# A change to a kernel

A Trainium2 kernel in Tile. Each change is traced through the code before it is run; then its result is given, and at the end why.

## The inputs

From the reference program:

~~~python
kernel_name = 'mk_conv_seq_d2_conv_nhwc64_547b87'
~~~

The reference program's inputs, by name, type and shape:

~~~text
x: float32 [8, 32, 32, 64]
L0_conv_W_curv: float32 [64, 64]
L0_conv_b_curv: float32 [64]
L0_conv_fn_gamma: float32 [64]
L0_conv_fn_beta: float32 [64]
L0_conv_W_det: float32 [64, 64]
L0_conv_b_det: float32 [64]
L0_conv_dw1: float32 [3, 3, 1, 64]
L0_conv_dw2: float32 [3, 3, 1, 64]
L0_conv_bn_gamma: float32 [64]
L0_conv_bn_beta: float32 [64]
L0_conv_W_coeff: float32 [128, 4]
L0_conv_b_coeff: float32 [4]
L0_conv_generators: float32 [4, 64, 64]
L0_conv_W_geo: float32 [384, 64]
L0_conv_b_geo: float32 [64]
L0_conv_W_hol: float32 [3, 64]
L0_conv_b_hol: float32 [64]
L0_conv_W_gate: float32 [64, 64]
L0_conv_b_gate: float32 [64]
L0_conv_layer_scale: float32 [64]
L1_conv_W_curv: float32 [64, 64]
L1_conv_b_curv: float32 [64]
L1_conv_fn_gamma: float32 [64]
L1_conv_fn_beta: float32 [64]
L1_conv_W_det: float32 [64, 64]
L1_conv_b_det: float32 [64]
L1_conv_dw1: float32 [3, 3, 1, 64]
L1_conv_dw2: float32 [3, 3, 1, 64]
L1_conv_bn_gamma: float32 [64]
L1_conv_bn_beta: float32 [64]
L1_conv_W_coeff: float32 [128, 4]
L1_conv_b_coeff: float32 [4]
L1_conv_generators: float32 [4, 64, 64]
L1_conv_W_geo: float32 [384, 64]
L1_conv_b_geo: float32 [64]
L1_conv_W_hol: float32 [3, 64]
L1_conv_b_hol: float32 [64]
L1_conv_W_gate: float32 [64, 64]
L1_conv_b_gate: float32 [64]
L1_conv_layer_scale: float32 [64]
~~~

## The kernel

This version passes the check below. Parts that the changes do not touch are left out, as marked.

~~~python
from contextlib import ExitStack, contextmanager
from itertools import islice
import concourse.bass as bass
import concourse.tile as tile
from concourse import mybir
from concourse._compat import with_exitstack
F32 = mybir.dt.float32
AF = mybir.ActivationFunctionType
ALU = mybir.AluOpType
B, HH, WW, D = 8, 32, 32, 64
S = HH * WW
NB = B // 2
CH = 512
G = 4
SHIFTS = (1, 2, 4)
EPS = 1e-6
P = 128
NW = 341
O1, O2, O3, O4 = 1, 5, 21, 85
VP = NW + 4
VW = NW + 16
S_D, S_3, S_I, S_2, A_4, A_D, A_3, A_1 = 128, 136, 160, 161, 177, 289, 297, 337
N_S, N_A = A_4, NW - S_2
A_REST = NW - 64
G_3R, G_2, G_3, G_I, G_1, G_H, G_F = 0, 24, 40, 80, 81, 85, 213
G_SHORT = (G_2, G_H + 8, G_H + 16)
M_GEO, M_GEOR, M_GN, M_GT, M_END = 6, 12, 15, 19, 23
NRAW = M_END * 64 + 8
B_CURV, B_DET, B_R, B_GATE, B_GEO, B_G, B_END = 0, 1, 2, 5, 6, 10, 14
(V_BCURV, V_GAMMA, V_BETA, V_BDET, V_BR, V_BNG, V_BNB, V_BGEO, V_BHOL, V_BGATE, V_LS, V_WH0) = (
    0, 1, 2, 3, 4, 7, 8, 9, 10, 11, 12, 13)
V_DW1, V_DW2, V_END = 14, 23, 32
C_ID, C_CEN, C_SEL, C_MV, C_MC, C_IDH, C_END = 0, 128, 256, 768, 770, 772, 804
K_MV, K_MC, K_IDH, K_END = 256, 258, 260, 292
SMALL = 9
HURRY = (6, 7)
PAIRS = (1, 3, 5)
ORDER = """
load:0 words:0 prep:0 stat:0 norm:0 coef:0 geo:0 cv1:0 cv2:0 v0:0 u0:0 u1:0 u2:0 u3:0 tr0:0 v1:0 tr1:0 gram:0 addg:0 fin:0 load:1 stat:1 norm:1 coef:1 geo:1 v0:1 u0:1 u1:1 u2:1 tr0:1 v1:1 tr1:1 gram:1 addg:1 load:2 stat:2 norm:2 coef:2 geo:2 cv1:2 cv2:2 u3:1 fin:1 v0:2 u0:2 u1:2 u2:2 u3:2 tr0:2 v1:2 tr1:2 gram:2 addg:2 fin:2 load:3 stat:3 norm:3 coef:3 geo:3 v0:3 u0:3 u1:3 u2:3 tr0:3 v1:3 tr1:3 gram:3 addg:3 stat:4 norm:4 coef:4 geo:4 cv1:4 cv2:4 u3:3 fin:3 v0:4 u0:4 u1:4 u2:4 u3:4 tr0:4 v1:4 tr1:4 fin:4 stat:5 norm:5 coef:5 geo:5 v0:5 u0:5 u1:5 u2:5 tr0:5 v1:5 tr1:5 stat:6 norm:6 coef:6 geo:6 cv1:6 cv2:6 u3:5 fin:5 v0:6 u0:6 u1:6 u2:6 u3:6 tr0:6 v1:6 tr1:6 fin:6 stat:7 norm:7 coef:7 geo:7 cv1:7 cv2:7 v0:7 u0:7 u1:7 u2:7 u3:7 tr0:7 v1:7 tr1:7 fin:7
"""
class Plan:
    SIGNAL = 0.08
    TABLES = (AF.Tanh, AF.Sqrt)
    class Group:
        pass
    class Engine:
        def __init__(self, plan, name, real):
            self.plan, self.name, self.real = plan, name, real
        def __getattr__(self, op):
            def issue(*args, **kwargs):
                self.plan.add(self.name, op, getattr(self.real, op), args, kwargs)
            return issue
    def __init__(self, tc):
        self.tc = tc
        self.groups = []
        self.open, self.depth = None, 0
        self.access = {}
        self.tags = {}
        self.stage, self.stages = None, {None: []}
    def engine(self, name, real):
        return Plan.Engine(self, name, real)
    def tile(self, pool, shape, tag, name, bufs):
        t = pool.tile(shape, F32, tag=tag, name=name, bufs=bufs)
        self.tags[t.tensor.name] = (tag, bufs)
        return t
    @contextmanager
    def together(self):
        self.depth += 1
        if self.depth == 1:
            self.open = [None]
        yield
        self.depth -= 1
        if self.depth == 0:
            self.open = None
    @staticmethod
    def extent(ap):
# ... lines 77 to 83 left out
        row, col = divmod(ap.offset % dims[0][0], pitch)
        rows = row + 1 + sum(st * (c - 1) // pitch for st, c in dims[1:] if st % pitch == 0)
        span = sum(st * (c - 1) for st, c in dims[1:] if st % pitch)
        if col + span < pitch:
            cols = col + span + 1
        else:
            rows += (col + span) // pitch
            col, cols = 0, pitch
        p = ap.start_partition()
        return ap.tensor.name, p, p + ap.shape[0], row, rows, col, cols, n
    def add(self, engine, op, call, args, kwargs):
        aps = [a for a in list(args) + list(kwargs.values()) if isinstance(a, bass.AP)]
        outs = [args[0]] + [kwargs[k] for k in ("accum_out",) if k in kwargs]
        if self.open is not None and self.open[0] is not None:
            g = self.open[0]
        else:
# ... lines 100 to 102 left out
            g.index = len(self.groups)
            self.groups.append(g)
            self.stages.setdefault(self.stage, []).append(g)
            if self.open is not None:
                self.open[0] = g
        assert g.engine == engine
        g.calls.append((op, call, args, kwargs))
        for a in aps:
            write = any(a is o for o in outs)
            name, *box, _ = self.extent(a)
            seen = self.access.setdefault(name, [])
            if name in self.tags and not seen:
                g.opens.append(name)
            bank = a.space == bass.MemoryType.PSUM
            for i, (h, other, w) in enumerate(seen):
                if h is g:
                    continue
                touch = (write or w) and all(
                    box[d] < other[d + 1] and other[d] < box[d + 1] for d in range(0, 6, 2)
                )
                if touch or (bank and h.engine != engine) or (i == 0 and name in self.tags):
                    (g.order if h.engine == engine and not h.dma and not g.dma else g.after).add(h)
            seen.append((g, box, write))
    def cost(self, g):
        total = transfer = 0.0
        free, begin = {}, -0.03
        for op, _, args, kwargs in g.calls:
            aps = [a for a in list(args) + list(kwargs.values()) if isinstance(a, bass.AP)]
            n = max(self.extent(a)[7] for a in aps)
            if g.dma:
                total += 1.2 if g.engine == "pool" else 0.65
                _, p0, p1, *_, n = self.extent(args[0])
                transfer += (p1 - p0) * n * 4 / (150e3 if "accum_op" in kwargs else 180e3)
            elif g.engine == "pe":
                _, p0, p1, *_, n = self.extent(args[0])
                _, k0, k1, *_ = self.extent(args[1])
                rows = range(k0 // 32, (k1 + 31) // 32) if k1 - k0 <= 64 else range(4)
                cols = range(p0 // 32, (p1 + 31) // 32) if p1 - p0 <= 64 else range(4)
                tiles = [(r, c) for r in rows for c in cols]
                begin = max([begin + (0.055 if k1 - k0 <= 32 else 0.03)] + [free.get(t, 0.0) for t in tiles])
                k = max(k1 - k0, p1 - p0)
# ... lines 144 to 147 left out
            elif g.engine == "dve":
                moving = [a for a in aps if self.extent(a)[7] > 1]
                if op == "reciprocal":
                    total += 0.1 + n * 6.5e-3
                elif len(moving) < 3 and all(a.space != bass.MemoryType.PSUM for a in moving):
                    total += 0.14 + n * 0.52e-3
                else:
                    total += 0.1 + n * 1.055e-3
            elif g.engine == "act":
                total += 0.2 + n * 0.833e-3
                g.table = args[2] if op == "activation" and args[2] in self.TABLES else None
            else:
                total += 0.1 + n * (0.5e-3 if op == "memset" else 2.3e-3)
        return total, transfer
    def schedule(self):
# ... lines 163 to 171 left out
        assert len(sequence) == len(self.groups), "the list leaves something out"
        waiting, free, users, of = {}, {}, {}, {}
        for i, g in enumerate(sequence):
            g.place, g.left = i, len(g.after) + len(g.order)
            for name in g.opens:
                tag, bufs = self.tags[name]
                waiting.setdefault(tag, []).append(name)
                free.setdefault(tag, [0.0] * bufs)
        for name in self.tags:
# ... lines 181 to 187 left out
        while ready:
            best = None
            for g in ready:
# ... lines 191 to 195 left out
                for name in g.opens:
                    tag = self.tags[name][0]
                    k = need.get(tag, 0)
                    if waiting[tag][k] != name or k >= len(free[tag]):
                        t = None
                        break
# ... lines 202 to 234 left out
    def issue(self):
        self.schedule()
        for g in sorted(self.groups, key=lambda g: (g.start, g.place)):
            for _, call, args, kwargs in g.calls:
                self.tc.keep_in_program_order(call(*args, **kwargs))
@with_exitstack
def conv_seq_kernel(ctx: ExitStack, tc: tile.TileContext, x, consts, packs, vecs, whols, bcoefs, out):
    nc = tc.nc
    plan = Plan(tc)
# ... lines 244 to 247 left out
    keep = ctx.enter_context(tc.tile_pool(name="keep", bufs=1))
    lay = ctx.enter_context(tc.tile_pool(name="lay", bufs=2))
    work = ctx.enter_context(tc.tile_pool(name="work", bufs=2))
    dram = ctx.enter_context(tc.tile_pool(name="dram", bufs=2, space=bass.MemoryType.DRAM))
    ps = ctx.enter_context(tc.tile_pool(name="ps", bufs=8, space=bass.MemoryType.PSUM))
    counter = [0]
    def name(s):
        counter[0] += 1
        return f"{s}_{counter[0]}"
    def bank(s="ps"):
        return plan.tile(ps, [P, CH], "ps", name(s), 8)
    def small(s):
        return plan.tile(work, [P, CH], "small", name(s), SMALL)
    def wide(s):
        return plan.tile(work, [P, G, CH], "wide", name(s), 4)
    cst = keep.tile([P, K_END], F32, tag="cst", name="cst")
    sp.dma_start(cst[:, 0:256], consts[:, 0:256])
    ident = cst[:, C_ID : C_ID + 128]
    eps_t = keep.tile([P, 1], F32, tag="eps", name="eps_t")
    dve.memset(eps_t, EPS)
    mv = keep.tile([P, 2, 2, 32], F32, tag="mv", name="mv")
    dve.memset(mv, 0.0)
    sel = keep.tile([P, 2, 128], F32, tag="sel", name="sel")
    idh = keep.tile([P, 64], F32, tag="idh", name="idh")
# ... lines 272 to 274 left out
    cen = keep.tile([P, 64], F32, tag="cen", name="cen")
# ... lines 276 to 278 left out
    idq = keep.tile([P, 32], F32, tag="idq", name="idq")
# ... lines 280 to 282 left out
    perm = keep.tile([P, 128], F32, tag="perm", name="perm")
    dve.memset(perm, 0.0)
    for to, of, n in (
        (0, G_H, 8), (S_3 - S_D, G_3 + 16, 24), (S_I - S_D, G_I, 1), (S_2 - S_D, G_2, 16),
        (A_D - A_REST + 64, G_H, 8), (A_3 - A_REST + 64, G_3, 40), (A_1 - A_REST + 64, G_1, 4),
    ):
        act.copy(perm[:, to : to + n], ident[:, of - G_2 : of - G_2 + n])
    X = keep.tile([P, NB * S], F32, tag="X", name="X")
    XNs = [keep.tile([P, HH + 2, WW + 2], F32, tag=f"XN{i}", name=f"XN{i}") for i in range(3)]
    Y4 = keep.tile([P, 4, 18, WW + 2], F32, tag="Y4", name="Y4")
    pool.memset(Y4, 0.0)
    Y1 = keep.tile([P, HH + 2, WW + 2], F32, tag="Y1", name="Y1")
# ... lines 295 to 299 left out
    def cols(q, c):
        return X[:, q * S + c * CH : q * S + (c + 1) * CH]
    def rows(t, c):
        return t[:, 1 + c * 16 : 17 + c * 16, 1 : WW + 1]
    def img(ap):
        return ap.rearrange("p (r w) -> p r w", w=WW)
    xr = x.rearrange("(h c p n) d -> c p h n d", h=2, c=2 * NB, p=P)
    outr = out.rearrange("(h c p n) d -> c p h (n d)", h=2, c=2 * NB, p=P)
    def load_chunk(q, c):
        xin = plan.tile(work, [P, 4, 2, 64], "small", name("xin"), SMALL)
        for h in range(2):
            (act if h and q == 0 else sp).dma_start(xin[:, :, h, :], xr[2 * q + c, :, h ^ c])
        pt = bank()
        for n in range(4):
            pe.transpose(pt[:, n * 128 : (n + 1) * 128], xin[:, n].rearrange("p h d -> p (h d)"), ident)
        act.copy(cols(q, c).rearrange("p (t n) -> p n t", n=4), pt.rearrange("p (n t) -> p n t", n=4))
    def store_chunk(q, c):
        pt = bank()
        xv = cols(q, c).rearrange("p (t n) -> p n t", n=4)
        for n in range(4):
            pe.transpose(pt[:, n * 128 : (n + 1) * 128], xv[:, n, :], ident)
        yo = plan.tile(work, [P, 2, 256], "small", name("yo"), SMALL)
        act.copy(yo.rearrange("p h (n d) -> p h n d", n=4), pt.rearrange("p (n h d) -> p h n d", n=4, h=2))
        for h in range(2):
            sp.dma_start(outr[2 * q + c][:, h], yo[:, h ^ c])
    class Layer:
        pass
    def letters_of(li):
        L = Layer()
        L.raw = wide(f"raw{li}").rearrange("p g n -> p (g n)")[:, 0:NRAW]
# ... lines 330 to 333 left out
        L.bd = lay.tile([P, B_END, 64], F32, tag="bd", name=f"bd{li}")
# ... lines 335 to 337 left out
        L.gw = lay.tile([P, G, 64], F32, tag="gw", name=f"gw{li}")
        dve.tensor_scalar_mul(L.gw, ga, -0.1)
        return L
    def prepare(L, li):
        side = sp if li else act
        raw, bd, gw = L.raw, L.bd, L.gw
        vec = lay.tile([P, V_END], F32, tag="vec", name=f"vec{li}")
# ... lines 345 to 349 left out
        bco = lay.tile([P, 1], F32, tag="bco", name=f"bco{li}")
# ... lines 351 to 356 left out
        geo = m[:, M_GEO : M_GEO + 6].rearrange("p (s t) d -> p t s d", t=2)
# ... lines 358 to 376 left out
        co = lay.tile([P, 2, 2, 32], F32, tag="co", name=f"co{li}")
# ... lines 378 to 384 left out
        br = lay.tile([P, 3], F32, tag="br", name=f"br{li}")
        tt(br, vec[:, V_BR : V_BR + 3], vec[:, V_BDET : V_BDET + 1].to_broadcast([P, 3]), ALU.add)
        dw2 = lay.tile([P, 9], F32, tag="dw2", name=f"dw2_{li}")
        dve.tensor_scalar_mul(dw2, vec[:, V_DW2 : V_DW2 + 9], vec[:, V_BNG : V_BNG + 1])
        dwx = lay.tile([P, 9], F32, tag="dwx", name=f"dwx{li}")
        for i in range(4):
            act.copy(dwx[i * 32 : i * 32 + 32], dw2[(i ^ 1) * 32 : (i ^ 1) * 32 + 32])
        taps = lay.tile([P, 3, 9, 32], F32, tag="taps", name=f"taps{li}")
        for i, w in enumerate((vec[:, V_DW1 : V_DW1 + 9], dw2, dwx)):
            tt(taps[:, i], w.unsqueeze(2).to_broadcast([P, 9, 32]), idq.unsqueeze(1).to_broadcast([P, 9, 32]), ALU.mult)
        lsh = lay.tile([P, 2], F32, tag="lsh", name=f"lsh{li}")
        dve.tensor_scalar_mul(lsh[:, 0:1], vec[:, V_LS : V_LS + 1], 0.5)
        dve.tensor_scalar_mul(lsh[:, 1:2], vec[:, V_BGATE : V_BGATE + 1], 0.5)
        hbc = lay.tile([P, 1], F32, tag="hbc", name=f"hbc{li}")
        tt(hbc, vec[:, V_BHOL : V_BHOL + 1], vec[:, V_BGEO : V_BGEO + 1], ALU.add)
        tt(hbc, hbc, vec[:, V_WH0 : V_WH0 + 1], ALU.add)
        wh2 = lay.tile([P, 3, 2, 64], F32, tag="wh2", name=f"wh2_{li}")
# ... lines 402 to 405 left out
        L.vec, L.wh, L.bco, L.co, L.hbc, L.br = vec, wh2, bco, co, hbc, br
        L.taps, L.lsh, L.dw2 = taps, lsh, dw2
        return L
    def v1(L, i):
        return L.vec[:, i : i + 1]
    def halves(specs):
        with plan.together():
            for h in range(2):
                for o, wt, mov, flip, start, stop in specs:
                    r = slice(h * 64, (h + 1) * 64)
                    t = (h ^ flip) * 64
                    pe.matmul(o[t : t + 64], wt[r], mov[r], start=start, stop=stop)
    def pairs_of_letters(L):
        gw, bd = L.gw, L.bd
        w2 = plan.tile(lay, [P, 24, 64], "w2", name("w2"), 1)
# ... lines 421 to 427 left out
        L.w2 = w2
        L.gram = plan.tile(lay, [P, NW + G_SHORT[2]], "gram", name("gram"), 1)
        L.parts = {}
    def gram(L, quarter):
        gw, bd, w2 = L.gw, L.bd, L.w2
        W = plan.tile(work, [P, 8, VP], "v", name("W"), 2)
        def js(jh):
            j0 = jh * 32 + quarter * 8
            return slice(j0, j0 + 8)
        def product(lefts, rights):
# ... lines 438 to 454 left out
            return [p[:, 0 : n * half] for p in pws]
        def place(at, words):
            act.copy(W[:, :, at : at + words.shape[1]], words.rearrange("p w j -> p j w"))
        letters = [bd[:, B_G + a] for a in range(G)]
# ... lines 459 to 486 left out
        L.parts[quarter] = pq = [bank("pq"), bank("pq")]
# ... lines 488 to 494 left out
    def add_gram(L, quarter):
        g0, g1, g2 = G_SHORT
        for pq, m, n, f in ((0, P, NW, 0), (1, g1 - g0, g2, NW)):
            to, part = L.gram[0:m, f : f + n], L.parts[quarter][pq][0:m, 0:n]
            if quarter == 0:
                dve.tensor_copy(to, part)
            else:
                dve.tensor_add(to, to, part)
    def traces_of_words(L):
        g0, g1, g2 = G_SHORT
        m = g1 - g0
        first, short = L.gram[:, 0:NW], L.gram[0:m, NW : NW + g2]
        T = lay.tile([P, N_S + N_A], F32, tag="T", name=name("T"))
        Tr = lay.tile([P, 16 + N_S], F32, tag="Tr", name=name("Tr"))
# ... lines 509 to 530 left out
        for d in range(1, 8):
            o = G_H + 16 * (8 - d)
            act.copy(back[:, d - 1, 0 : 16 - d], first[:, o + d : o + 16])
            act.copy(back[:, d - 1, 16 - d : 16], first[:, o : o + d])
        back = back.rearrange("p d x -> p (d x)")
        act.mul(T[:, 0:16], first[:, G_F : G_F + 16], 2.0)
        tt(T[:, 16:S_D], first[:, G_F + 16 : NW], back, ALU.add)
        tt(T[:, a0 + A_4 : a0 + A_D], back, first[:, G_F + 16 : NW], ALU.subtract)
        act.copy(T[0:16, N_S : a0 + A_4], t[0:16, N_S : a0 + A_4])
        act.copy(T[0:16, a0 + A_D :], t[0:16, a0 + A_D :])
        pt = bank()
        pe.transpose(pt[0:16, 0:128], T[:, N_S : a0 + A_4], ident)
        act.copy(T[0:16, a0 + A_4 : a0 + A_D], pt[0:16, 16:128])
        pe.transpose(pt[0:49, 128:256], T[:, S_D:N_S], ident)
        act.copy(Tr[0:49, 16 : 16 + S_D], pt[0:49, 128:256])
        pt = bank()
        pe.matmul(pt[64:128, 0:128], T[:, a0 + A_REST :], ident, start=True, stop=True)
        act.copy(Tr[64:128, 13:141], pt[64:128, 0:128])
        dve.memset(Tr[64:76], 0.0)
        pt = bank()
        with plan.together():
            for to, of, n in ((0, S_D, 49), (64, a0 + A_D, 52)):
                pe.matmul(pt[to : to + 64, 0:n], perm[0:m, to : to + 64], t[:, of : of + n], start=True, stop=True)
        for to, n, at in ((0, 49, 16 + S_D), (64, 52, 141)):
            act.copy(Tr[to : to + 64, at : at + n], pt[to : to + 64, 0:n])
        L.T, L.Tr = T, Tr
    class Unit:
        R = None
        @property
        def L(self):
            return Ls[self.n // NB]
    def statistics(U):
        L, q, XN = U.L, U.q, U.XN
        xs = [cols(q, c) for c in range(2)]
        U.xs = [xs[0], exchanged(xs[1], "xf")]
        st = bank("st")
        pc, px = [bank(), bank()], [bank(), bank()]
        halves([(pc[c], L.bd[:, B_CURV], xs[c], c, True, True) for c in range(2)])
        halves([(px[c], cen, xs[c], c, True, True) for c in range(2)])
        U.cv, sqs, t2s = [], [], []
        for c in range(2):
            U.cv.append(small("cv"))
            act.activation(U.cv[c], pc[c], AF.Tanh, bias=v1(L, V_BCURV))
            sqs.append(small("sq"))
            act.activation(sqs[c], px[c], AF.Square)
            act.copy(rows(XN, c), img(px[c]))
            t2s.append(small("t2"))
            act.activation(t2s[c], U.cv[c], AF.Square)
        for j, squares in enumerate((sqs, t2s)):
            with plan.together():
                for c in range(2):
                    for i in range(4):
# ... lines 583 to 586 left out
        U.st = st
    def normalise(U):
        L, XN, st = U.L, U.XN, U.st
        dev = small("dev")
        act.activation(dev[:, 0:256], st[:, 0:256], AF.Sqrt, bias=eps_t)
        rden = plan.tile(work, [P, 128], "rden", name("rden"), 1)
        dve.scalar_tensor_tensor(rden, dev[:, 128:256], 1.0, dev[:, 0:128], ALU.add, ALU.mult)
        dve.reciprocal(rden, rden)
        pr = [bank() for i in range(4)]
        with plan.together():
            for c in range(2):
                for i in range(4):
                    r = slice(32 * i, 32 * i + 32)
                    pe.matmul(pr[i][:, c * 128 : (c + 1) * 128], sel[r, c], rden[r], start=True, stop=True)
        for i in range(4):
            xn = XN[:, 1 : HH + 1].rearrange("p (c i r) w -> p i c r w", c=2, i=4)[:, i, :, :, 1 : WW + 1]
            dve.tensor_mul(xn, xn, pr[i][:, 0:256].rearrange("p (c r w) -> p c r w", c=2, w=WW))
        for c in range(2):
            xn = rows(XN, c)
            act.activation(xn, xn, AF.Identity, bias=v1(L, V_BETA), scale=v1(L, V_GAMMA))
    def coefficients(U, c, f):
        cb = plan.tile(work, [P, G, CH], "cb", name("cb"), 4)
        for h in range(2):
            sp.dma_start(cb[h * 64 : (h + 1) * 64], U.cd[h ^ f, :, c * CH : (c + 1) * CH].partition_broadcast(64))
        return cb
    def coefficients_of(U):
        L, q, XN = U.L, U.q, U.XN
        xn = [rows(XN, c) for c in range(2)]
        pd = [bank(), bank()]
        halves([(pd[c], L.bd[:, B_DET], xn[c], c, True, True) for c in range(2)])
        det, sq = [], []
        for c in range(2):
            det.append(small("det"))
            act.activation(det[c], pd[c], AF.Identity, bias=v1(L, V_BDET))
            sq.append(wide("sq"))
            act.activation(sq[c][:, 3], pd[c], AF.Square, bias=v1(L, V_BDET))
        p8 = bank()
        with plan.together():
            for j, rows8 in enumerate((det, U.cv)):
                for i in range(4):
# ... lines 627 to 629 left out
                    )
        c8 = small("c8")
        act.activation(c8[:, 0:256], p8[:, 0:256], AF.Tanh, bias=L.bco)
        cd = plan.tile(dram, [2, G, S + 8], "cd", name("cd"), 4)
        cf = cd.rearrange("h g s -> (h g) s")
        for i in range(4):
            sp.dma_start(cf[:, i * 256 : (i + 1) * 256], c8[32 * i : 32 * i + 8, 0:256])
        sp.dma_start(cf[:, S : S + 8], c8[0:8, 0:8])
        ct = plan.tile(work, [P, 8, 11], "ct", name("ct"), 1)
        sp.dma_start(ct, bass.AP(tensor=cf.tensor, offset=cf.offset, ap=[[8, P], [S + 8, 8], [1, 11]]))
        U.cd = cd
        U.cb = [coefficients(U, 0, 0), coefficients(U, 1, 0)]
        ce = plan.tile(work, [P, 11, 2, 6], "cj", name("cj"), 2)
        turned = ct.rearrange("p (h g) j -> p j h g", h=2)
        act.copy(ce[:, :, :, 0:4], turned)
        act.copy(ce[:, :, :, 4:6], turned[:, :, :, 0:2])
        U.ce = ce
        U.sq = sq
    def features(U):
        L, XN, sq = U.L, U.XN, U.sq
        xn = [rows(XN, c) for c in range(2)]
        for i in range(3):
            pr = [bank(), bank()]
            halves([(pr[c], L.bd[:, B_R + i], xn[c], c, True, True) for c in range(2)])
            for c in range(2):
                act.activation(sq[c][:, i], pr[c], AF.Square, bias=L.br[:, i : i + 1])
        pg = [bank(), bank()]
        for i in range(4):
            halves([(pg[c], L.bd[:, B_GEO + i], sq[c][:, i], c, i == 0, i == 3) for c in range(2)])
        U.geo = []
        for c in range(2):
            geo = plan.tile(work, [P, CH], "GEO", name("GEO"), 4)
            act.copy(geo, pg[c])
            U.geo.append(geo)
    def tap(t, i):
        return t[:, i // 3 : i // 3 + HH, i % 3 : i % 3 + WW]
    def inner(t):
        return t[:, 1 : HH + 1, 1 : WW + 1]
    TURN = (0, 2, 1, 3)
    def convolve_on_vector(U):
        act.mul(inner(Y1), tap(U.XN, 0), v1(U.L, V_DW1))
        for i in range(1, 9):
            dve.scalar_tensor_tensor(inner(Y1), tap(U.XN, i), v1(U.L, V_DW1 + i), inner(Y1), ALU.mult, ALU.add)
    def convolve_again_on_vector(U):
        xn = inner(U.XN)
        act.activation(xn, xn, AF.Identity, bias=v1(U.L, V_BNB), scale=-1.0)
        for i in range(9):
            dve.scalar_tensor_tensor(xn, tap(Y1, i), U.L.dw2[:, i : i + 1], xn, ALU.mult, ALU.add)
    def shifted(i, k):
        return 16 * k + i // 3, 16 * k + i // 3 + 16, i % 3, i % 3 + WW
    def convolve_once(U):
        if U.n in PAIRS:
            return
        if U.n - 1 not in PAIRS:
            convolve_on_vector(U)
            return
        pair = (units[U.n - 1], U)
        py = [bank("py") for k in range(4)]
        for part in range(3):
            with plan.together():
                for i in range(3 * part, 3 * part + 3):
                    for r in range(4):
                        p = slice(32 * r, 32 * r + 32)
                        for k in range(4):
                            o = (r + TURN[k]) % 4 * 32
                            y0, y1, x0, x1 = shifted(i, k % 2)
                            V = pair[k // 2]
                            pe.matmul(
                                py[k][o : o + 32], V.L.taps[p, 0, i], V.XN[p, y0:y1, x0:x1],
                                start=(i == 0), stop=(i == 8),
                            )
        for k in range(4):
            act.copy(Y4[:, k, 1:17, 1 : WW + 1], img(py[k]))
            row, of = (17, slice(0, WW)) if k % 2 == 0 else (0, slice(CH - WW, CH))
            for h in range(2):
                act.copy(Y4[h * 64 : (h + 1) * 64, k, row, 1 : WW + 1], py[k ^ 1][(1 - h) * 64 : (2 - h) * 64, of])
    def convolve_again(U):
        if U.n in PAIRS:
            return
        if U.n - 1 not in PAIRS:
            convolve_again_on_vector(U)
            return
        pair = (units[U.n - 1], U)
        py = [bank("py") for k in range(4)]
        for part in range(3):
            with plan.together():
                for i in range(3 * part, 3 * part + 3):
                    for r in range(4):
# ... lines 718 to 725 left out
        for k in range(4):
            V = pair[k // 2]
            xn = rows(V.XN, k % 2)
            dve.scalar_tensor_tensor(xn, img(py[k]), v1(V.L, V_BNB), xn, ALU.add, ALU.subtract)
    def exchanged(src, s):
        t = small(s)
        d = t if len(src.shape) == 2 else img(t)
        for h in range(2):
            act.copy(d[h * 64 : (h + 1) * 64], src[(1 - h) * 64 : (2 - h) * 64])
        return t
    def spread(cb, xk):
        u = wide("u")
        if len(xk.shape) == 2:
            dve.tensor_mul(u, cb, xk.unsqueeze(1).to_broadcast([P, G, CH]))
        else:
            dve.tensor_mul(
                u.rearrange("p g (r w) -> p g r w", w=WW),
                cb.rearrange("p g (r w) -> p g r w", w=WW),
                xk.unsqueeze(1).to_broadcast([P, G, CH // WW, WW]),
            )
        return u
    def apply(L, us, more=()):
        pa = [bank(), bank()]
        with plan.together():
            for g in range(G):
                halves([(pa[c], L.bd[:, B_G + g], us[c][:, g], c, g == 0, g == G - 1 and not more) for c in range(2)])
            for i, pair in enumerate(more):
                halves([(pa[c], idh, pair[c], c, False, i == len(more) - 1) for c in range(2)])
        return pa
    def word_coefficients(U, b):
        tt = dve.tensor_tensor
        c0, c1 = U.ce[:, 0:10, b], U.ce[:, 1:11, b]
        def of_pairs(s, left, right, op):
            t = plan.tile(work, [P, 10, 24], s, name(s), 1)
            tt(
                t.rearrange("p j (a b) -> p j a b", b=4),
                left.unsqueeze(3).to_broadcast([P, 10, 6, 4]),
                right,
                op,
            )
            return t
        def along(t):
            return t[:, :, 0:4].unsqueeze(2).to_broadcast([P, 10, 6, 4])
        ut = of_pairs("ut", c1, along(c0), ALU.mult)
        un = of_pairs("un", c0, along(c1), ALU.mult)
        u1 = of_pairs("u1", c0, c1.unsqueeze(3).to_broadcast([P, 10, 6, 4]), ALU.add)
        near, far = slice(0, 8), slice(2, 10)
        def ahead(t, d0, d1, step, n):
            s = t[:, :, d0 * step : d0 * step + n]
            ap = [list(x) for x in s.ap]
            return bass.AP(tensor=s.tensor, offset=s.offset, ap=[ap[0], ap[1], [step, d1 - d0], [1, n]])
        def here(t, nd):
            return t[:, :, 0:16].unsqueeze(2).to_broadcast([P, 8, nd, 16])
        def block(t, at, nd):
            return t[:, 0:8, at : at + 16 * nd].rearrange("p j (d x) -> p j d x", x=16)
        v = plan.tile(work, [P, 8, VP], "v", name("v"), 2)
        pv = plan.tile(work, [P, 4, VW], "pv", name("pv"), 2)
        scr = pv.rearrange("p j w -> p (j w)")[:, 0:1024].rearrange("p (j x) -> p j x", j=8)
        tt(block(v, 0, 9), here(ut[:, near], 9), ahead(un[:, far], 0, 9, 1, 16), ALU.mult)
        pool.memset(v[:, :, S_I:S_2], 1.0)
        tt(block(scr, 0, 8), ahead(ut[:, near], 1, 9, 1, 16), here(un[:, far], 8), ALU.mult)
        tt(v[:, :, A_4:A_3], v[:, :, 16:S_3], scr[:, :, 0:120], ALU.subtract)
        tt(v[:, :, 16:S_3], v[:, :, 16:S_3], scr[:, :, 0:120], ALU.add)
        fwd, rev = block(v, A_3, 3), block(scr, 0, 2)
        tmp, tmr = block(scr, 32, 3), block(scr, 32, 2)
        tt(fwd, here(u1[:, near], 3), ahead(ut[:, far], 0, 3, 4, 16), ALU.mult)
        tt(tmp, here(un[:, near], 3), ahead(u1[:, far], 0, 3, 4, 16), ALU.mult)
        tt(fwd, fwd, tmp, ALU.add)
        tt(rev, ahead(u1[:, near], 1, 3, 4, 16), here(ut[:, far], 2), ALU.mult)
        tt(tmr, ahead(un[:, near], 1, 3, 4, 16), here(u1[:, far], 2), ALU.mult)
        tt(rev, rev, tmr, ALU.add)
        pairs = v[:, :, A_3 + 16 : A_1]
        tt(v[:, :, S_3:S_I], pairs, scr[:, :, 0:24], ALU.subtract)
        tt(pairs, pairs, scr[:, :, 0:24], ALU.add)
        tt(v[:, :, A_1:NW], u1[:, near, 0:16:4], u1[:, far, 0:16:4], ALU.add)
        v2 = v[:, :, S_2:A_4]
        tt(
            scr[:, :, 0:16].rearrange("p j (a b) -> p j a b", a=4),
            u1[:, near, 0:16].rearrange("p j (a b) -> p j a b", a=4),
            u1[:, far, 0:16:4].unsqueeze(2).to_broadcast([P, 8, 4, 4]),
            ALU.mult,
        )
        tt(v2, un[:, near, 0:16], un[:, far, 0:16], ALU.add)
        tt(v2, v2, scr[:, :, 0:16], ALU.add)
        tt(pv[:, :, 0:16], un[:, 0:4, 0:16], un[:, 4:8, 0:16], ALU.add)
        for a, z, a_from in ((0, 112, 1), (112, P - 1, 113), (P - 1, P, 0)):
            sp.dma_start(pv[a:z, :, 16:VW], v[a_from : a_from + z - a, 0:4, 0:NW])
        pool.dma_start(pv[:, :, 16:VW], v[:, 0:4, 0:NW], accum_op=ALU.add)
        return v, pv
    def correlate(U, v, pv):
        pc = [bank("pc"), bank("pc")]
        for to, m0, f, n in ((pc[0][:, 0:N_S], 0, 16, N_S), (pc[0][:, N_S : N_S + N_A], S_2, 16 + S_2, N_A)):
            with plan.together():
                for j in range(4):
                    pe.matmul(to, v[:, 4 + j, m0 : m0 + 128], pv[:, j, f : f + n], start=(j == 0), stop=(j == 3))
        n = 16 + N_S
        with plan.together():
            for j in range(4):
                for t, m0, f in ((0, S_D, 0), (64, A_REST, VW - n)):
                    pe.matmul(
                        pc[1][t : t + 64, 0:n], v[:, 4 + j, m0 : m0 + 64], pv[:, j, f : f + n], start=(j == 0), stop=(j == 3)
                    )
        return pc
    def contract(U, b, pc):
        if U.R is None:
            U.R = plan.tile(work, [P, 3, 2], "R", name("R"), 2)
            U.R2 = plan.tile(work, [P, 2], "R2", name("R2"), 2)
        T, Tr, R, R2 = U.L.T, U.L.Tr, U.R, U.R2
        dump = small("dump")
        bs, i, n = slice(b, b + 1), S_I - S_D, 16 + N_S
        stt = dve.scalar_tensor_tensor
        stt(dump[:, 0 : N_S + N_A], pc[0][:, 0 : N_S + N_A], 1.0, T, ALU.mult, ALU.mult, accum_out=R[:, 0, bs])
        stt(dump[:, 0:n], pc[1][:, 0:n], 1.0, Tr, ALU.mult, ALU.mult, accum_out=R[:, 1, bs])
        stt(
            dump[i : i + 1, 0:16], pc[1][i : i + 1, 0:16], 1.0, Tr[i : i + 1, 16 + S_2 : n], ALU.mult, ALU.mult,
            accum_out=R2[i : i + 1, bs],
        )
        act.activation(R[:, 2, bs], pc[0][:, S_I:S_2], AF.Copy, scale=T[:, S_I:S_2])
        act.activation(
            R[0:64, 2, bs], pc[1][0:64, 16 + S_I : 16 + S_2], AF.Identity, bias=R[0:64, 2, bs], scale=Tr[0:64, 16 + S_I : 16 + S_2]
        )
    def hol_bias(U):
        L, R, R2, i = U.L, U.R, U.R2, S_I - S_D
        dve.tensor_add(R[i : i + 1, 2], R[i : i + 1, 2], R[i : i + 1, 1])
        ph = bank()
        o = ph[:, 0:2]
        with plan.together():
            pe.matmul(o, L.wh[:, 2], R[:, 0], start=True, stop=False)
            pe.matmul(o, L.wh[:, 2], R[:, 1], start=False, stop=False)
            pe.matmul(o, L.wh[:, 1], R[:, 2], start=False, stop=False)
            pe.matmul(o, L.wh[i : i + 1, 0], R2[i : i + 1], start=False, stop=True)
        hb = plan.tile(work, [P, 2], "hb", name("hb"), 2)
        act.activation(hb[0:64], ph[0:64, 0:2], AF.Identity, bias=L.hbc[0:64])
        for i in range(2):
            act.activation(hb[64:128, i : i + 1], ph[64:128, 1 - i : 2 - i], AF.Identity, bias=L.hbc[64:128])
        return hb
    def add_later(to, of):
        pool.dma_start(to, of, accum_op=ALU.add)
    def start_skip(U):
        U.pa = apply(U.L, [spread(U.cb[c], U.xs[c]) for c in range(2)])
    def second_skip(U):
        turned = plan.tile(work, [P, G, CH], "cb", name("cb"), 4)
        for h in range(2):
            act.copy(turned[h * 64 : (h + 1) * 64], U.cb[1][(1 - h) * 64 : (2 - h) * 64])
        cbs = [U.cb[0], turned]
        us = []
        for c in range(2):
            us.append(spread(cbs[c], U.pa[c]))
            y1 = small("y1")
            act.mul(y1, U.pa[c], -0.3)
            pool.dma_start(cols(U.q, c), y1, accum_op=ALU.add)
        U.pa = apply(U.L, us)
    def third_skip(U):
        us = []
        for c in range(2):
            u = wide("u")
            dve.scalar_tensor_tensor(
                u, U.pa[c].unsqueeze(1).to_broadcast([P, G, CH]), -0.001, U.cb[c], ALU.mult, ALU.mult
            )
            us.append(u)
            y2 = small("y2")
            act.mul(y2, U.pa[c], 0.03)
            x = cols(U.q, c)
            if c == 0:
                pool.dma_start(x, y2, accum_op=ALU.add)
            else:
                for h in range(2):
                    pool.dma_start(x[h * 64 : (h + 1) * 64], y2[(1 - h) * 64 : (2 - h) * 64], accum_op=ALU.add)
        pa = apply(U.L, us)
        for c in range(2):
            x = cols(U.q, c)
            if U.n in HURRY:
                dve.tensor_add(x, x, pa[c])
            else:
                y3 = small("y3")
                act.copy(y3, pa[c])
                add_later(x, y3)
    def traces(U, b, vp):
        contract(U, b, correlate(U, *vp))
    def stream(U):
        cx = [rows(U.XN, c) for c in range(2)]
        us = [spread(U.cb[c], cx[c]) for c in range(2)]
        for c in range(2):
            dve.tensor_add(img(U.geo[c]), img(U.geo[c]), cx[c])
        pa = apply(U.L, us, more=(U.geo,) if U.n in HURRY else ())
        U.stream = [small("stream"), small("stream")]
        for c in range(2):
            act.copy(U.stream[c], pa[c])
            if U.n not in HURRY:
                add_later(U.stream[c], U.geo[c])
    def finish(U):
        L = U.L
        hb = hol_bias(U)
        for c in range(2):
            act.activation(U.stream[c], U.stream[c], AF.Identity, bias=hb[:, c : c + 1])
        pg = [bank(), bank()]
        end = U.n == 2 * NB - 1
        halves([(pg[c], L.bd[:, B_GATE], U.stream[c], 0 if end else c, True, True) for c in range(2)])
        for c in range(2):
            gate = small("gate")
            act.activation(gate, pg[c], AF.Tanh, bias=L.lsh[:, 1:2], scale=0.5)
            if c and not end:
                gate = exchanged(gate, "gx")
            x = cols(U.q, c)
            if U.n in HURRY:
                dve.scalar_tensor_tensor(gate, gate, 1.0, U.stream[c], ALU.add, ALU.mult)
                dve.scalar_tensor_tensor(x, gate, L.lsh[:, 0:1], x, ALU.mult, ALU.add)
            else:
                act.mul(U.stream[c], U.stream[c], L.lsh[:, 0:1])
                dve.scalar_tensor_tensor(gate, gate, 1.0, U.stream[c], ALU.add, ALU.mult)
                add_later(x, gate)
        if U.last:
            for c in range(2):
                store_chunk(U.q, c)
    units = []
    for n in range(2 * NB):
        U = Unit()
        U.n, U.q, U.last, U.XN = n, n % NB, n >= NB, XNs[n % 3]
        units.append(U)
    Ls = [None, None]
    def load(U):
        if not U.last:
            if U.n == 0:
                Ls[0] = letters_of(0)
            load_chunk(U.q, 0)
            load_chunk(U.q, 1)
            if U.n == 0:
                sp.dma_start(cst[:, 256:K_END], consts[:, C_MV:C_END])
                sp.dma_start(sel.rearrange("p c n -> p (c n)"), consts[:, C_SEL : C_SEL + 256])
                for i in range(2):
                    for c in range(2):
                        dve.tensor_copy(mv[:, i, c, c : c + 8 : 4], cst[:, K_MV + 2 * i : K_MV + 2 * i + 2])
                prepare(Ls[0], 0)
    def prepare_next(U):
        if U.n == 0:
            Ls[1] = letters_of(1)
            prepare(Ls[1], 1)
    def gram_of_next(U):
        if U.n < 4:
            if U.n == 0:
                pairs_of_letters(Ls[1])
            gram(Ls[1], U.n)
    def add_gram_of_next(U):
        if U.n < 4:
            add_gram(Ls[1], U.n)
        if U.n == 3:
            traces_of_words(Ls[1])
    def first_words(U):
        if U.n == 0:
            pairs_of_letters(Ls[0])
            for quarter in range(4):
                gram(Ls[0], quarter)
                add_gram(Ls[0], quarter)
            traces_of_words(Ls[0])
    def first_v(U):
        U.v0 = word_coefficients(U, 0)
    def second_v(U):
        U.v1 = word_coefficients(U, 1)
    def first_traces(U):
        traces(U, 0, U.v0)
    def second_traces(U):
        traces(U, 1, U.v1)
    stages = dict(
        load=load,
        words=first_words,
        prep=prepare_next,
        stat=statistics,
        norm=normalise,
        coef=coefficients_of,
        geo=features,
        cv1=convolve_once,
        cv2=convolve_again,
        v0=first_v,
        u0=start_skip,
        u1=second_skip,
        u2=third_skip,
        u3=stream,
        tr0=first_traces,
        v1=second_v,
        tr1=second_traces,
        gram=gram_of_next,
        addg=add_gram_of_next,
        fin=finish,
    )
    late = ("u3", "fin")
    def record(U, names):
        for stage in names:
            plan.stage = f"{stage}:{U.n}"
            stages[stage](U)
    for U in units:
        for stage in stages:
            if U.n not in PAIRS or stage not in late:
                record(U, [stage])
            if stage == "cv2" and U.n - 1 in PAIRS:
                record(units[U.n - 1], late)
    plan.issue()
# ... lines 1022 to 1036 left out
def _layer(np, inputs, li):
    w = {k[len(f"L{li}_conv_") :]: np.asarray(v) for k, v in inputs.items() if k.startswith(f"L{li}_conv_")}
    geo = w["W_geo"].reshape(6, 64, 64)
    mats = [w["W_curv"], w["W_det"]] + [np.roll(w["W_det"], s, axis=1) for s in SHIFTS] + [w["W_gate"]]
    mats += list(geo) + [np.roll(geo[2 * i + 1], s, axis=0) for i, s in enumerate(SHIFTS)]
    mats += list(w["generators"]) + [g.T for g in w["generators"]]
    mats += [w["W_coeff"][:64], w["W_coeff"][64:]]
# ... lines 1044 to 1054 left out
def kernel(**inputs):
# ... lines 1056 to 1059 left out
    from concourse.bass_utils import run_bass_kernel_spmd as _run
    nc = _bacc.Bacc("TRN2", target_bir_lowering=False, num_devices=1)
    arrays = {}
    def given(name, a):
        a = _np.ascontiguousarray(a)
        arrays[name] = a
        return nc.dram_tensor(name, a.shape, _mybir.dt.from_np(a.dtype), kind="ExternalInput").ap()
# ... lines 1067 to 1070 left out
    out = nc.dram_tensor("out_0", (B * S, D), _mybir.dt.float32, kind="ExternalOutput").ap()
    with _tile.TileContext(nc) as tc:
        conv_seq_kernel(tc, x, consts, *args, out)
    r = _run(nc, [arrays], core_ids=[0])
    return _np.asarray(r.results[0]["out_0"]).reshape(B, HH, WW, D)
~~~

## The check

Each version is built for the chip and then run in the instruction-level simulator with its race detector on. The run must end, and the outputs must be finite and agree with the reference within bounds. A version can fail by a data race, a semaphore race, a deadlock, NaN or inf, wrong values, a read of memory that it has not written, or a refusal by the build. The simulator fills memory that was never written with NaN and refuses most reads of bytes that still belong to an earlier tile. Tile gives a tile its slot at its first write; tiles of one tag take their slots in the order in which the code first writes them, while other ready work may be reordered; a deadlock over slots is found when the kernel is built. The race detector takes semaphore waits and drains, with what follows from them, as order. Queue order serves between TensorE's matmuls and transposes, except in the row-tile case below; on another engine it does not order a compute instruction's write after an earlier compute instruction's read, whatever the distance. It also counts as data races, when nothing orders them, two engines on one PSUM bank and 32-partition quadrant, reads included; two matmuls from different row tiles of one tiling mode into one bank and quadrant; and two Pool instructions in which different Q7 cores both read or both write the same 16 partitions, the cores being counted from each operand's start partition. A wait on an engine's compute instruction covers its earlier compute instructions. Most reads of SBUF or PSUM bytes last written under another tensor's name are refused, padding included.

## Change 1, to the kernel above

~~~diff
--- before.py
+++ after.py
@@ -33,10 +33,10 @@
 C_ID, C_CEN, C_SEL, C_MV, C_MC, C_IDH, C_END = 0, 128, 256, 768, 770, 772, 804
 K_MV, K_MC, K_IDH, K_END = 256, 258, 260, 292
 SMALL = 9
-HURRY = (6, 7)
+COPIED = (1, 3, 5)
 PAIRS = (1, 3, 5)
 ORDER = """
-load:0 words:0 prep:0 stat:0 norm:0 coef:0 geo:0 cv1:0 cv2:0 v0:0 u0:0 u1:0 u2:0 u3:0 tr0:0 v1:0 tr1:0 gram:0 addg:0 fin:0 load:1 stat:1 norm:1 coef:1 geo:1 v0:1 u0:1 u1:1 u2:1 tr0:1 v1:1 tr1:1 gram:1 addg:1 load:2 stat:2 norm:2 coef:2 geo:2 cv1:2 cv2:2 u3:1 fin:1 v0:2 u0:2 u1:2 u2:2 u3:2 tr0:2 v1:2 tr1:2 gram:2 addg:2 fin:2 load:3 stat:3 norm:3 coef:3 geo:3 v0:3 u0:3 u1:3 u2:3 tr0:3 v1:3 tr1:3 gram:3 addg:3 stat:4 norm:4 coef:4 geo:4 cv1:4 cv2:4 u3:3 fin:3 v0:4 u0:4 u1:4 u2:4 u3:4 tr0:4 v1:4 tr1:4 fin:4 stat:5 norm:5 coef:5 geo:5 v0:5 u0:5 u1:5 u2:5 tr0:5 v1:5 tr1:5 stat:6 norm:6 coef:6 geo:6 cv1:6 cv2:6 u3:5 fin:5 v0:6 u0:6 u1:6 u2:6 u3:6 tr0:6 v1:6 tr1:6 fin:6 stat:7 norm:7 coef:7 geo:7 cv1:7 cv2:7 v0:7 u0:7 u1:7 u2:7 u3:7 tr0:7 v1:7 tr1:7 fin:7
+load:0 words:0 prep:0 stat:0 norm:0 coef:0 geo:0 cv1:0 cv2:0 v0:0 u0:0 u1:0 u2:0 gp:0 u3:0 tr0:0 v1:0 tr1:0 gram:0 addg:0 fin:0 load:1 stat:1 norm:1 coef:1 geo:1 v0:1 u0:1 u1:1 u2:1 tr0:1 v1:1 tr1:1 gram:1 addg:1 load:2 stat:2 norm:2 coef:2 geo:2 cv1:2 cv2:2 u3:1 fin:1 v0:2 u0:2 u1:2 u2:2 gp:2 u3:2 tr0:2 v1:2 tr1:2 gram:2 addg:2 fin:2 load:3 stat:3 norm:3 coef:3 geo:3 v0:3 u0:3 u1:3 u2:3 tr0:3 v1:3 tr1:3 gram:3 addg:3 stat:4 norm:4 coef:4 geo:4 cv1:4 cv2:4 u3:3 fin:3 v0:4 u0:4 u1:4 u2:4 gp:4 u3:4 tr0:4 v1:4 tr1:4 fin:4 stat:5 norm:5 coef:5 geo:5 v0:5 u0:5 u1:5 u2:5 tr0:5 v1:5 tr1:5 stat:6 norm:6 coef:6 geo:6 cv1:6 cv2:6 u3:5 fin:5 v0:6 u0:6 u1:6 u2:6 gp:6 u3:6 tr0:6 v1:6 tr1:6 fin:6 stat:7 norm:7 coef:7 geo:7 cv1:7 cv2:7 v0:7 u0:7 u1:7 u2:7 gp:7 u3:7 tr0:7 v1:7 tr1:7 fin:7
 """
 class Plan:
     SIGNAL = 0.08
@@ -648,19 +648,46 @@
     def features(U):
         L, XN, sq = U.L, U.XN, U.sq
         xn = [rows(XN, c) for c in range(2)]
-        for i in range(3):
+        if U.n in COPIED:
+            for i in range(3):
+                pr = [bank(), bank()]
+                halves([(pr[c], L.bd[:, B_R + i], xn[c], c, True, True) for c in range(2)])
+                for c in range(2):
+                    act.activation(sq[c][:, i], pr[c], AF.Square, bias=L.br[:, i : i + 1])
+            pg = [bank(), bank()]
+            for i in range(4):
+                halves([(pg[c], L.bd[:, B_GEO + i], sq[c][:, i], c, i == 0, i == 3) for c in range(2)])
+            U.geo = []
+            for c in range(2):
+                geo = plan.tile(work, [P, CH], "GEO", name("GEO"), 2)
+                act.copy(geo, pg[c])
+                U.geo.append(geo)
+            return
+        for i in (0, 2):
             pr = [bank(), bank()]
-            halves([(pr[c], L.bd[:, B_R + i], xn[c], c, True, True) for c in range(2)])
+            halves([(pr[c], L.bd[:, B_R + i], xn[c], c ^ (i == 0), True, True) for c in range(2)])
             for c in range(2):
                 act.activation(sq[c][:, i], pr[c], AF.Square, bias=L.br[:, i : i + 1])
-        pg = [bank(), bank()]
-        for i in range(4):
-            halves([(pg[c], L.bd[:, B_GEO + i], sq[c][:, i], c, i == 0, i == 3) for c in range(2)])
-        U.geo = []
-        for c in range(2):
-            geo = plan.tile(work, [P, CH], "GEO", name("GEO"), 4)
-            act.copy(geo, pg[c])
-            U.geo.append(geo)
+    def feature_sums(U):
+        if U.n in COPIED:
+            return
+        L, sq = U.L, U.sq
+        xn = [rows(U.XN, c) for c in range(2)]
+        U.sums = sums = [bank(), bank()]
+        pr = [bank(), bank()]
+        def feature(c):
+            return pr[c], L.bd[:, B_R + 1], xn[c], 1 - c, True, True
+        def term(c, i, start=False, stop=False):
+            return sums[c], L.bd[:, B_GEO + i], sq[c][:, i], int(i < 2), start, stop
+        halves([feature(0), term(1, 3, start=True)])
+        act.activation(sq[0][:, 1], pr[0], AF.Square, bias=L.br[:, 1:2])
+        with plan.together():
+            halves([term(0, 0, start=True), term(1, 2)])
+            halves([term(0, 1), feature(1)])
+        act.activation(sq[1][:, 1], pr[1], AF.Square, bias=L.br[:, 1:2])
+        with plan.together():
+            halves([term(1, 1), term(0, 2)])
+            halves([term(1, 0), term(0, 3)])
     def tap(t, i):
         return t[:, i // 3 : i // 3 + HH, i % 3 : i % 3 + WW]
     def inner(t):
@@ -744,11 +771,12 @@
                 xk.unsqueeze(1).to_broadcast([P, G, CH // WW, WW]),
             )
         return u
-    def apply(L, us, more=()):
-        pa = [bank(), bank()]
+    def apply(L, us, more=(), pa=None):
+        first = pa is None
+        pa = pa or [bank(), bank()]
         with plan.together():
             for g in range(G):
-                halves([(pa[c], L.bd[:, B_G + g], us[c][:, g], c, g == 0, g == G - 1 and not more) for c in range(2)])
+                halves([(pa[c], L.bd[:, B_G + g], us[c][:, g], c, first and g == 0, g == G - 1 and not more) for c in range(2)])
             for i, pair in enumerate(more):
                 halves([(pa[c], idh, pair[c], c, False, i == len(more) - 1) for c in range(2)])
         return pa
@@ -859,8 +887,6 @@
         for i in range(2):
             act.activation(hb[64:128, i : i + 1], ph[64:128, 1 - i : 2 - i], AF.Identity, bias=L.hbc[64:128])
         return hb
-    def add_later(to, of):
-        pool.dma_start(to, of, accum_op=ALU.add)
     def start_skip(U):
         U.pa = apply(U.L, [spread(U.cb[c], U.xs[c]) for c in range(2)])
     def second_skip(U):
@@ -894,25 +920,25 @@
         pa = apply(U.L, us)
         for c in range(2):
             x = cols(U.q, c)
-            if U.n in HURRY:
-                dve.tensor_add(x, x, pa[c])
-            else:
-                y3 = small("y3")
-                act.copy(y3, pa[c])
-                add_later(x, y3)
+            dve.tensor_add(x, x, pa[c])
     def traces(U, b, vp):
         contract(U, b, correlate(U, *vp))
     def stream(U):
         cx = [rows(U.XN, c) for c in range(2)]
         us = [spread(U.cb[c], cx[c]) for c in range(2)]
-        for c in range(2):
-            dve.tensor_add(img(U.geo[c]), img(U.geo[c]), cx[c])
-        pa = apply(U.L, us, more=(U.geo,) if U.n in HURRY else ())
+        if U.n in COPIED:
+            for c in range(2):
+                dve.tensor_add(img(U.geo[c]), img(U.geo[c]), cx[c])
+            pa = apply(U.L, us, more=(U.geo,))
+            U.stream = [small("stream"), small("stream")]
+            for c in range(2):
+                act.copy(U.stream[c], pa[c])
+            return
+        turned = exchanged(cx[1], "cx")
+        apply(U.L, us, pa=U.sums)
         U.stream = [small("stream"), small("stream")]
-        for c in range(2):
-            act.copy(U.stream[c], pa[c])
-            if U.n not in HURRY:
-                add_later(U.stream[c], U.geo[c])
+        dve.tensor_add(img(U.stream[0]), img(U.sums[0]), cx[0])
+        dve.tensor_add(U.stream[1], U.sums[1], turned)
     def finish(U):
         L = U.L
         hb = hol_bias(U)
@@ -926,14 +952,9 @@
             act.activation(gate, pg[c], AF.Tanh, bias=L.lsh[:, 1:2], scale=0.5)
             if c and not end:
                 gate = exchanged(gate, "gx")
+            dve.scalar_tensor_tensor(gate, gate, 1.0, U.stream[c], ALU.add, ALU.mult)
             x = cols(U.q, c)
-            if U.n in HURRY:
-                dve.scalar_tensor_tensor(gate, gate, 1.0, U.stream[c], ALU.add, ALU.mult)
-                dve.scalar_tensor_tensor(x, gate, L.lsh[:, 0:1], x, ALU.mult, ALU.add)
-            else:
-                act.mul(U.stream[c], U.stream[c], L.lsh[:, 0:1])
-                dve.scalar_tensor_tensor(gate, gate, 1.0, U.stream[c], ALU.add, ALU.mult)
-                add_later(x, gate)
+            dve.scalar_tensor_tensor(x, gate, L.lsh[:, 0:1], x, ALU.mult, ALU.add)
         if U.last:
             for c in range(2):
                 store_chunk(U.q, c)
@@ -993,6 +1014,7 @@
         norm=normalise,
         coef=coefficients_of,
         geo=features,
+        gp=feature_sums,
         cv1=convolve_once,
         cv2=convolve_again,
         v0=first_v,
~~~

### Trace

1. Hunks in order.
 - `HURRY` becomes `COPIED = (1, 3, 5)`, and `ORDER` gains `gp:n` for n = 0, 2, 4, 6, 7, after `u2:n` and before `u3:n`.
 - `features`: the old path stays for COPIED units, with tag `GEO` at 2 bufs. Other units compute features 0 and 2 only, feature 0 with the opposite flip.
 - `feature_sums` is new: four `ps` banks (`pr` x2, `sums` x2), reading XN and `sq`.
 - `apply` can accumulate onto given banks. `add_later` is removed.
 - `third_skip` always adds from PSUM on `dve`.
 - `stream`: COPIED units take the `more` path. The rest accumulate on `U.sums`, then add `cx` through `dve`, with one more `small` tile `cx`.
 - `finish` always takes the old HURRY arithmetic. `stages` gets `gp` between `geo` and `cv1`.

2. Units and stages. NB = 4, so there are units 0 to 7. `feature_sums` returns at once for 1, 3, 5, which have no `gp` in `ORDER`; 0, 2, 4, 6, 7 each have one. The list and the recorded stages agree as far as printed; the schedule's reading lines are partly left out.

3. Does `gp` read XN before or after `cv2` rewrites it? `ORDER` puts it after, but recording follows the dict, so `gp` is recorded before `cv1`/`cv2`. `Plan.add` sees the later write of XN touch the earlier PE read and puts `gp` into that write's `after`. So `cv2` is held until feature 1 has read the normalised image, and the values are the intended ones.

4. Can this hold produce a slot cycle? Unit 0: `cv2:0` opens no tile. It waits for `gp:0`, which needs `sq` and banks released by `u0` to `u2`, none of which need `cv2:0`. No cycle there.
 Unit 2 is harder. `cv2:2` opens four `py` banks before `gp:2`. The steps for k = 0, 1 write unit 1's XN; unit 1 is COPIED, so no `gp` holds them, and two banks free. The steps for k = 2, 3 write unit 2's XN and wait for `gp:2`. Two banks stay held, leaving six. In between `u3:1` takes 2, `fin:1` takes 1 and then 2, and `u0:2`, `u1:2`, `u2:2` take 2 each, an older pair being freed once read: at most 2 + 4 = 6. Then `gp:2` takes 4 while `u2`'s pair may still be live: 8 of 8. Units 4 and 6 repeat this. Unit 7 is like unit 0.

5. Tag `wide`, 4 bufs. `sq` (2) now lives until `gp`. `u3:1`, `u0:2`, `u1:2`, `u2:2` each need 2, and each earlier pair is freed by its `apply` before the next pair's operands exist. 2 + 2 = 4 suffices.

6. Tag `small`, 9 bufs. In `u3` there are `cx` plus two `stream`; the live others are few, as `xf` ends at `u0` and `y1`, `y2` end with their DMAs. `y3` is gone. `GEO` at 2: only units 1, 3, 5 write it, and unit 1's pair is last read in `u3:1`, ahead of `geo:3` in the list. SBUF use shrinks.

7. Row tiles. `halves` uses row half h and output half h ^ flip, so a change of flip on one bank means two row tiles on one bank and quadrant. `term` uses `int(i < 2)`: flip 1 for i = 0, 1 and flip 0 for i = 2, 3. Is each switch ordered by a wait?
 - `sums[0]`: terms 0 and 1 in group B (flip 1), then 2 and 3 in group C (flip 0).
 - `sums[1]`: term 3 in A and term 2 in B (flip 0), then 1 and 0 in C (flip 1).
 The last matmul of B is `feature(1)` for h = 1. `act.activation(sq[1][:, 1], pr[1], ...)` reads all of `pr[1]`, so it waits for that matmul, and the wait covers every earlier TensorE instruction, both `sums` banks' terms among them. Group C begins with `term(1, 1)` at h = 0, which reads `sq[1][:, 1]` and so waits for that activation. `term(0, 2)` stands behind it in the queue. Every flip change therefore lies behind a PE to ACT to PE wait chain. The Trainium skill warns that different row tiles on one bank need such software synchronisation, and here it exists.

8. `apply(U.L, us, pa=U.sums)` uses flip c: flip 0 on `sums[0]`, whose last terms had flip 0, and flip 1 on `sums[1]`, whose last terms had flip 1. No new row-tile change. `pr[0]` has flip 1 throughout and `pr[1]` flip 0.

9. Accumulation flags. `sums[1]` starts in `term(1, 3, start=True)` and `sums[0]` in `term(0, 0, start=True)`, each for both 64-partition halves. No later matmul on those banks has start, since `first` is False in `apply`. The Trainium skill says bits are cleared over the bank in the quadrants written and later matmuls add; all 512 columns are written by the start, so nothing stale is added. Stop comes at g = 3, before the reads.

10. Layout. `load_chunk` stores chunk 1 with image halves swapped (`h ^ c`), and `px[c]` with flip c makes XN straight for both chunks.
 - c = 1: features 0 and 1 use flip 0, so straight; terms with flip 1 make them swapped. Feature 2 and det squared use flip 1, so swapped; flip 0 terms keep them swapped. `us` straight with flip 1 gives swapped. `exchanged(cx[1])` is swapped.
 - c = 0: features 0 and 1 are swapped and turned back; the rest are straight.
 So `stream[1]` is swapped, which is what `hb[:, 1]`, the exchanged gate and `cols(q, 1)` use.
 The removed `add_later(U.stream[c], U.geo[c])` added a straight `geo[1]` to a swapped stream, while the HURRY path flipped it through `idh`. The new code follows the flipped form everywhere. The old discrepancy must have lain within the bounds; the new form is the one the flips support.

11. COPIED units use `more=(U.geo,)` with flip c, the same row tiles as the letters. `idh` is now needed by `apply` at unit 1 instead of unit 6; its fill is in left-out lines, but it is a kept tile set up before the units, so its dependencies are tracked by name.

12. Operands. `dve.tensor_add(img(U.stream[0]), img(U.sums[0]), cx[0])` has one PSUM and one SBUF input, shapes [128, 16, 32]. `dve.tensor_add(U.stream[1], U.sums[1], turned)` is [128, 512] fp32. `exchanged` handles a three-dimensional source through `img(t)`, and both halves of `turned` are written before the read. The fp32 output goes to SBUF.

13. Removed DMAs. `dve.tensor_add(x, x, pa[c])` follows Pool accumulate DMAs of `y1`, `y2` into the same x. Those overlap by name, so Tile makes `dve` wait for their completion, both halves for c = 1. `finish` then writes x on `dve` with the scale in `L.lsh[:, 0:1]`, replacing the `act.mul` by the same factor.

14. Weighing. The riskiest new access is the row-tile switch within `sums`; `term(1, 1)` at the head of group C closes it through the activation on `pr[1]`. Next is the bank budget around `cv2:2`, which fits in eight. No fault follows from the printed lines; some doubt stays with the left-out scheduler and `gram` lines. The forecast is a pass.

Verdict before the run: it passes the check (chance of passing: 83 in 100).

### Result

The version passed the check.

## Why change 1 passed

A near version failed with a data race:

~~~text
PsumBankConflict: PSUM bank conflict (core 0): PE WRITE(ps_113_219) and the earlier PE WRITE(ps_113_219) both use PSUM bank 0, partitions 0-31, and nothing orders them: the earlier instruction is PE instruction #420 and engine PE is only synchronized with PE instructions through #401. PSUM collision: two Tensor Engine matmuls from different row tiles (stationary operands at SBUF partitions 64 and 0, tiling mode 64x64) write the same PSUM bank quadrant (partitions 0-63 and 0-63) without ordering. The PE array runs different row tiles of one tiling mode concurrently; on trn2 this is NRT error 1004 (PSUM_COLLISION) at 4 or more fp32 columns per matmul and silently wrong sums at 1-2 columns.
[cut]
~~~

From that version to this one (the hunks that bear on the fault; one other is left out):

~~~diff
--- before.py
+++ after.py
@@ -663,15 +663,30 @@
                 act.copy(geo, pg[c])
                 U.geo.append(geo)
+            return
+        for i in (0, 2):
+            pr = [bank(), bank()]
+            halves([(pr[c], L.bd[:, B_R + i], xn[c], c ^ (i == 0), True, True) for c in range(2)])
+            for c in range(2):
+                act.activation(sq[c][:, i], pr[c], AF.Square, bias=L.br[:, i : i + 1])
     def feature_sums(U):
         if U.n in COPIED:
             return
-        U.sums = [bank(), bank()]
-        w = U.L.bd[:, B_GEO : B_GEO + 4]
+        L, sq = U.L, U.sq
+        xn = [rows(U.XN, c) for c in range(2)]
+        U.sums = sums = [bank(), bank()]
+        pr = [bank(), bank()]
+        def feature(c):
+            return pr[c], L.bd[:, B_R + 1], xn[c], 1 - c, True, True
+        def term(c, i, start=False, stop=False):
+            return sums[c], L.bd[:, B_GEO + i], sq[c][:, i], int(i < 2), start, stop
+        halves([feature(0), term(1, 3, start=True)])
+        act.activation(sq[0][:, 1], pr[0], AF.Square, bias=L.br[:, 1:2])
         with plan.together():
-            for i in range(2):
-                for k in (i, i + 2):
-                    j = 2 * i + 2 - k
-                    halves([(U.sums[0], w[:, k], U.sq[0][:, k], int(k < 2), i == 0 and k == i, False),
-                            (U.sums[1], w[:, j], U.sq[1][:, j], int(j < 2), i == 0 and k == i, False)])
+            halves([term(0, 0, start=True), term(1, 2)])
+            halves([term(0, 1), feature(1)])
+        act.activation(sq[1][:, 1], pr[1], AF.Square, bias=L.br[:, 1:2])
+        with plan.together():
+            halves([term(1, 1), term(0, 2)])
+            halves([term(1, 0), term(0, 3)])
     def tap(t, i):
         return t[:, i // 3 : i // 3 + HH, i % 3 : i % 3 + WW]
~~~

The easiest place to break was the change of flip inside each `sums` bank. `halves` puts the stationary operand in row half h and the output in half h ^ flip, so flip 1 followed by flip 0 writes one bank quadrant from row tiles 64 and 0. Both the stated check and the PSUM page of the Trainium skill require software ordering between different row tiles; queue order is not enough.

Here `sums[0]` takes terms 0 and 1, then 2 and 3, while `sums[1]` takes 3 and 2, then 1 and 0. Each bank switches once, between the second and third matmul runs. The second run ends with `feature(1)`. `act.activation(sq[1][:, 1], pr[1], ...)` waits for it, and so for every earlier PE instruction. `term(1, 1)`, first in the third run, reads `sq[1][:, 1]` and waits for that activation. `apply` then keeps each bank's last flip.

The near version ran its eight terms in one `together` with `int(k < 2)` and `int(j < 2)`, changing flip with nothing from another engine between. Its message fits: stationary partitions 64 and 0, both writing partitions 0-63, PE synchronised only through #401 when the earlier write is #420. It does not say which `sums` bank; in the printed lines each of the two changes flip three times in that run.

On a chip. No chip run of this version is shown, and a pass in the simulator leaves that open.

The trace in hindsight. The forecast was right. Step 7 decided it, with the PE to ACT to PE chain through `pr[1]`; step 8 rightly found no further flip change in `apply`. No step's conclusion proved false here, but step 5's reason does not hold from `u3:1` to `u0:2`: `spread(U.cb[c], U.xs[c])` reads what `load:2`, `stat:2` and `coef:2` filled, so its operands do not wait for the `apply` of `u3:1`; only the four `wide` slots hold it back. Step 4's bank list is incomplete: for unit 6 it omits the two `pt` banks of `store_chunk` in `fin:5`, and it rests on the left-out scheduler. Step 10's "must have lain within the bounds" is an inference from the earlier pass; the size of that difference is not run separately. Step 6's "live others are few" was not counted. The pass settles that the bank and `small` slots build without deadlock and that the values meet the bounds in the simulator.

To carry over. When matmuls with different `flip` accumulate into one PSUM bank, find for each switch of row tile on one quadrant, in one tiling mode, a wait (here through another engine) that covers the last matmul before it there, or an explicit drain; PE queue order does not serve there.
